# A change to a kernel

A Trainium2 kernel in raw Bass. Each change is traced through the code before it is run; then its result is given, and at the end why.

## The inputs

The reference program's inputs, by name, type and shape:

~~~text
x: float32 [4, 512, 512]
ctx_1024: float32 [4, 512, 256]
L0_attn_weight_qkv: float32 [768, 512]
L0_attn_weight_proj: float32 [512, 512]
L0_xattn_in_proj_w: float32 [512, 256]
L0_xattn_conv_w: float32 [512, 4]
L0_xattn_conv_b: float32 [512]
L0_xattn_x_proj_w: float32 [48, 512]
L0_xattn_dt_proj_w: float32 [512, 16]
L0_xattn_dt_proj_b: float32 [512]
L0_xattn_A_log: float32 [512, 16]
L0_xattn_D: float32 [512]
L0_ffn_lut: float32 [16]
L0_ffn_gate_idx: int32 [1376, 512]
L0_ffn_up_idx: int32 [1376, 512]
L0_ffn_down_idx: int32 [512, 1376]
~~~

## The kernel

This version passes the check below. Parts that the changes do not touch are left out, as marked.

~~~python
import concourse.bass as bass
from concourse import mybir
from contextlib import ExitStack
S, L, H = 4, 512, 512
QT, HD = 4, 32
DM, DI, DS, DR, TAPS = 256, 512, 16, 16, 4
P = 128
LQ = L // S
ET = DI // P
HT = H // P
CR = 4
DR_RING = 8
# ... lines 13 to 16 left out
FT = -(-F // P)
# ... lines 18 to 20 left out
def decoder_kernel(nc, xT, x, ctxT, wqkvT, wpT, ipT, chan, xpT, dtT, lut, idx, ident_c, headsum_c, spread_c,
# ... lines 22 to 32 left out
    with top:
        def sem(name, ctx=top):
            return ctx.enter_context(nc.semaphore(name))
        ident = top.enter_context(nc.sbuf_tensor("ident", [P, P], f32))
        banks = top.enter_context(nc.psum_tensor("banks", [P, 8, 512], f32))
        stats = top.enter_context(nc.sbuf_tensor("stats", [P, 4, 6], f32))
        meanvar = top.enter_context(nc.sbuf_tensor("meanvar", [P, 4, 2], f32))
        vareps = top.enter_context(nc.sbuf_tensor("vareps", [P, 4], f32))
        rstd = top.enter_context(nc.sbuf_tensor("rstd", [P, 4], f32))
        shift = top.enter_context(nc.sbuf_tensor("shift", [P, 4], f32))
        minus_half = top.enter_context(nc.sbuf_tensor("minus_half", [P, 4], f32))
        layer(nc, top, ident, banks, (stats, meanvar, vareps, rstd, shift, minus_half), xT, x, ctxT, wqkvT, wpT,
              ipT, chan, xpT, dtT, ident_c, x1_scratch, y_scratch, y2_scratch, c_scratch, lut, idx, x2_scratch,
              wd_scratch, w0_scratch, out)
def layer(nc, top, ident, banks, ln, xT, x, ctxT, wqkvT, wpT, ipT, chan, xpT, dtT, ident_c, x1_scratch,
# ... lines 48 to 50 left out
    stats, meanvar, vareps, rstd, shift, minus_half = ln
    def sem(name):
        return top.enter_context(nc.semaphore(name))
    NH = 4 * QT
    scan_buffers, row_buffers, ffn_buffers = ExitStack(), ExitStack(), ExitStack()
    with scan_buffers as ctx:
        def sb(name, shape, dt=f32):
            return ctx.enter_context(nc.sbuf_tensor(name, shape, dt))
# ... lines 59 to 89 left out
    ROW = HT * L
    with row_buffers as ctx:
        ctx.enter_context(nc.sbuf_tensor("gates_at", [P, 40], f32))
        gate_in = ctx.enter_context(nc.sbuf_tensor("gate_in", [P, 2, ROW], f32))
        rows_in = ctx.enter_context(nc.sbuf_tensor("rows_in", [P, S - 1, 2 * ROW], f32))
    with ffn_buffers as ctx:
        def sb(name, shape, dt=f32):
            return ctx.enter_context(nc.sbuf_tensor(name, shape, dt))
# ... lines 98 to 120 left out
        (ip_in, ch_in, ident_in, wqkv_in, wp_in, w_in, ctx_in, xT_in, x_in, negA_ready, setup_done, mask_ready, half_ready,
# ... lines 122 to 126 left out
         rstd_ready, mean_rstd_ready, shift_ready, x1_ready, c_stored, x1_out, y_out, ysum_out) = [sem(n) for n in (
# ... lines 128 to 132 left out
             "rstd_ready mean_rstd_ready shift_ready x1_ready c_stored x1_out y_out ysum_out").split()]
        added = [sem(f"added{r}") for r in range(GR)]
        crep_in = [sem(f"crep_in{r}") for r in range(CR)]
        UN = DS * ET
        UNITS = S * UN
        G0 = DS * S - DS // 2
        N_W = 3
        OWN_FROM = 3
        SUM_LAG = 7
# ... lines 142 to 181 left out
        ORDERED = RAMP_JOBS + [job for b in range(S) for n in range(DS) for et in range(ET) for job in jobs_of(b, n, et)]
        N_RAMP = len(RAMP_JOBS)
        BANK = [at % 8 if at < N_RAMP else NB + at % (8 - NB) for at in range(len(ORDERED))]
        bank_of = lambda job: BANK[ORDERED.index(job)]
        def group_sum(g):
            if g >= G0:
                return ysum_out, ET * (g - G0) + ET
# ... lines 189 to 206 left out
        def bank_freed(job):
            at = ORDERED.index(job)
            before = [ORDERED[i] for i in range(at) if BANK[i] == BANK[at]]
            return freed(before[-1]) if before else ()
        def ramp_freed(bank):
            return freed([ORDERED[i] for i in range(N_RAMP) if BANK[i] == bank][-1])
        flat_x2T = x2T[:].rearrange("p b s t n -> p (b s t n)")
        flat_h = hT[:].rearrange("p f n -> p (f n)")
        taken = [rows_in[:, b, :] for b in range(S - 1)] + [flat_h[:, 0:2 * ROW]]
        yb = [t[:, 0:ROW].rearrange("p (t l) -> p t l", l=L) for t in taken]
# ... lines 217 to 224 stand in the diff
        WD, HG, HTILE = FT * H, 512, FT * P
        wd = [flat_x2T[:, s * WD:(s + 1) * WD].rearrange("p (f n) -> p f n", n=H) for s in range(2)]
        hg = [[flat_x2T[:, 2 * WD + (2 * r + s) * HG:2 * WD + (2 * r + s + 1) * HG] for s in range(2)]
              for r in range(2)]
        at_lo = 2 * WD + 4 * HG
        h_hi = [w[:].rearrange("p b c n -> p (b c n)")[:, 0:HTILE].rearrange("p (f n) -> p f n", n=P) for w in wgu]
        h_lo = [flat_x2T[:, at_lo + r * HTILE:at_lo + (r + 1) * HTILE].rearrange("p (f n) -> p f n", n=P)
# ... lines 232 to 240 left out
        first_idx_in, first_lut_in, first_gap_step, first_bits_step, first_leaf_ready, first_end_ready, first_mux_ready, first_stored, first_in = [
            sem(n) for n in ("first_idx_in first_lut_in first_gap_step first_bits_step first_leaf_ready first_end_ready "
                             "first_mux_ready first_stored first_in").split()]
        x2_out = [sem(f"x2_out{b}") for b in range(S)]
        x1_in = [sem(f"x1_in{b}") for b in range(S)]
        y_in = [sem(f"y_in{b}") for b in range(S)]
# ... lines 247 to 259 stand in the diff
                 "res4_ready stat4_ready mv4_ready ve4_ready rstd4_ready shift4_ready out_ready stored").split()]
        TT = S * L // P
        GT = 4
        TB = S * L // 512
        RR = 4
        LEAF_ROLE = [0, 1, 2, 3, 1, 3, 2, 4]
# ... lines 266 to 273 left out
        BYTE_BITS = sum(1 << (shift + k) for k, shift in enumerate(SHIFTS))
        LAST = FT - 1
        SECOND = ("gate_up", 1)
        def nth_chunk(kind, f):
            if kind == "gate_up":
                return f * 2 - 2
            return f * 2 + (0 if isinstance(f, int) and f == LAST else 1)
        def side(kind, f):
            if kind == "gate_up":
                return 1
            return 1 if isinstance(f, int) and f == LAST else 0
        def loads_of(kind, f):
            if kind == "gate_up":
                return f
            return f + 1
        def wide(kind):
            return 2 * H if kind == "gate_up" else H
        def buffer(role, kind, parity):
            if role:
                return leaf[:, ROLES[parity][role], 0:wide(kind)]
            return w_gu[:].rearrange("p w n -> p (w n)") if kind == "gate_up" else w_down[:]
        def bit_of(k, kind, parity):
            return idx_sb[:, parity, 0:wide(kind)].bitcast(u8).rearrange("p (n four) -> p n four", four=4)[:, :, k]
        HALVES = [(b, (2 * h, 2 * h + 1)) for b in range(S) for h in range(2)]
# ... lines 298 to 306 left out
        with nc.Block() as block:
            @block.sync
            def _(sp):
# ... lines 310 to 331 left out
                def repeat_c(g):
                    m, n = divmod(g, DS)
# ... lines 334 to 351 left out
                def load_idx(kind, f):
                    first = 0 if kind == "gate_up" else 2 * H
                    par = side(kind, f)
                    sp.dma_start(idx_sb[:, par, 0:wide(kind)], idx[f, :, first:first + wide(kind)])\
# ... lines 356 to 358 left out
                def store_x2(b):
                    sp.wait_ge(x2_ready, b * 4 + 4)
# ... lines 361 to 364 left out
                def load_row(b):
# ... lines 366 to 368 left out
                    sp.dma_start(yb[b], y_scratch[b].rearrange("(p t) l -> p t l", p=P)).then_inc(y_in[b], 16)
# ... lines 370 to 417 left out
                sp.wait_ge(decay_ready, UNITS)
# ... lines 419 to 423 left out
                load_idx(*SECOND)
# ... lines 425 to 429 left out
                chunk_done(*SECOND)
                load_idx("gate_up", 2)
                with sp.Fori(0, LAST - 2) as f:
# ... lines 433 to 435 left out
                    chunk_done("gate_up", f + 2)
                    load_idx("gate_up", f + 3)
# ... lines 438 to 440 left out
                chunk_done("gate_up", LAST)
# ... lines 442 to 452 left out
                for t in range(TT + 2):
                    if t < TT:
                        if t >= RR:
                            sp.wait_ge(stored, (t - RR) * 16 + 16)
                        b, c = divmod(t, 4)
                        sp.dma_start(res[:, t % RR, :], x2_scratch[b, c * P:(c + 1) * P, :]).then_inc(x2_in, 16)
                        sp.wait_ge(x2_in, 16 * t + 16)
                    if t >= 2:
                        b, c = divmod(t - 2, 4)
# ... lines 462 to 465 left out
            def _(pe):
# ... lines 467 to 563 left out
                def input_transposed(k):
                    g, et = divmod(k, ET)
# ... lines 566 to 572 left out
                def state_summed(g, et):
                    if g == G0 and et == 0:
                        pe.wait_ge(res_ready, S * S)
                        pe.wait_ge(attT_ready, S * S)
                    if on_vector(g, et):
                        pe.wait_ge(scan_ready, ET * g + et + 1)
                    else:
# ... lines 580 to 588 stand in the diff
                for _ in range(WARM):
                    mm(banks[:, 7, :], state[:, 0, 0, 0:P], state[:, 0, 0, :], start=True, stop=True)
                pe.wait_ge(ip_in, 16)
                pe.wait_ge(ident_in, 16)
                for job in RAMP_JOBS:
                    do_job(job)
                for k in range(UNITS):
                    input_transposed(k)
                    for job in jobs_of(k // UN, k // ET % DS, k % ET):
# ... lines 598 to 612 stand in the diff
                        for et in range(ET):
                            last = nc.tensor.transpose(banks[:, y_bank(k, i), et * P:(et + 1) * P],
                                                       yb[b][:, et, lt * P:(lt + 1) * P], ident[:])
                        last.then_inc(yT_out, 1)
                def x2_over(k):
                    b, lts = HALVES[k]
                    pe.wait_ge(x2_ready, 2 * k + 2)
                    if k % S:
                        pe.wait_ge(x2lo_ready, 2 * k)
                    for ht in range(HT):
                        for i, lt in enumerate(lts):
                            at = ht % 2 * 2 + i
                            last = nc.tensor.transpose(banks[:, x2T_bank(k, ht // 2), at * P:(at + 1) * P],
                                                       x1b[b][:, lt, ht * P:(ht + 1) * P], ident[:])
                        if ht % 2:
                            last.then_inc(x2T_out, 1)
                def gate_up(f, par, blocks=range(TB), first=False, halves=range(2)):
                    pe.wait_ge(wlo_ready, f + 1)
                    for tb in blocks:
                        if first:
                            pe.wait_ge(x2lo_ready, 4 + 4 * tb)
                            pe.wait_ge(x1y_ready, 8 + tb // 2 * 8)
                        else:
                            pe.wait_ge(h_ready, f * 4 - 3 + tb)
                        for w in halves:
                            for t in range(HT):
                                for n, (ws, xs) in enumerate(((0, 0), (0, 1), (1, 0))):
                                    last = mm(banks[:, 2 * tb + w, :], wgu[par][:, w, ws, t * P:(t + 1) * P],
                                              x2T[:, tb, xs, t, :],
                                              start=t == 0 and n == 0, stop=t == HT - 1 and n == 2)
# ... lines 643 to 658 stand in the diff
                def down(bank, f, hi, lo):
                    rows = P if f < FT - 1 else FLAST
                    for n, (h, w) in enumerate(((hi, wd[0]), (hi, wd[1]), (lo, wd[0]))):
                        last = mm(banks[:, bank, :], h[0:rows], w[0:rows, f, :],
                                  start=f == 0 and n == 0, stop=f == FT - 1 and n == 2)
                    return last
                pe.wait_ge(h_ready, FT * 4)
# ... lines 666 to 674 left out
                def four_tiles(t0, first=False):
                    for d in range(4):
                        pe.wait_ge(hlo_ready, t0 + d - GT + 1)
                        if not first:
# ... lines 679 to 682 left out
                four_tiles(GT, first=True)
# ... lines 684 to 686 left out
            def _(act):
                A = nc.scalar.activation
# ... lines 689 to 695 left out
                A(negA[:], a_log, ACT.Exp).then_inc(negA_ready, 1)
                def keep_in(m, et):
# ... lines 698 to 701 left out
                    A(conv_in[:, et, :], banks[:, bank_of(("in", m, et)), :], ACT.Identity, bias=conv_b(et),
                      scale=conv_w(et, TAPS - 1)).then_inc(xp_ready, 1)
                def silu_u(m):
                    if m:
                        act.wait_ge(y_init, 16 * m)
                    for et in range(ET):
                        act.wait_ge(tap_ready, (TAPS - 1) * (ET * m + et + 1))
                        A(u[:, et, :], conv_in[:, et, :], ACT.Silu).then_inc(u_ready, 1)
                    nc.scalar.preload_act_table_set("natural_log_exp_and_others")
                def keep_kv(c, s):
# ... lines 712 to 715 left out
                    A(kv[:, s, :], banks[:, bank_of(("kv", c, s)), 0:2 * P], ACT.Copy).then_inc(kv_ready, 1)
                def keep_bc(m):
# ... lines 718 to 724 left out
                    A(bc_dt[0:3 * DS, :], banks[0:3 * DS, bank_of(("xp", m, 0)), :], ACT.Copy).then_inc(bc_ready, 1)
                def keep_bt(m):
                    act.wait_ge(bt_out, m + 1)
                    A(BT[:, m % 2].rearrange("p c n -> p (c n)"), banks[:, bank_of(("bt", m, 0)), 0:S * DS], ACT.Copy)\
                        .then_inc(bt_ready, 1)
                def softplus_parts(m, pair):
                    for et in pair:
# ... lines 732 to 734 left out
                        A(log_term[:, et, :], banks[:, bank_of(("dt", m, et)), :], ACT.Abs).then_inc(abs_ready, 1)
                    for et in pair:
# ... lines 737 to 739 left out
                        A(banks[:, bank_of(("expneg", m, et)), :], log_term[:, et, :], ACT.Exp, scale=-1.0)\
                            .then_inc(expneg_ready, 1)
                    for et in pair:
                        act.wait_ge(expneg_ready, ET * m + et + 1)
                        A(log_term[:, et, :], banks[:, bank_of(("expneg", m, et)), :], ACT.Ln, bias=1.0)\
                            .then_inc(log_ready, 1)
                def keep_uT(m):
                    if m >= 2:
                        act.wait_ge(scaled_ready, S * DS * (m - 1))
                    for lc in range(S):
                        act.wait_ge(uT_out, S * m + lc + 1)
                        A(duT[m % 2][:, lc, :], banks[:, bank_of(("uT", m, lc)), :], ACT.Copy).then_inc(uT_ready, 1)
                def skip_term(m):
                    act.wait_ge(xproj_out, m + 1)
                    act.wait_ge(uT_out, S * m + S)
                    for et in range(ET):
                        A(u[:, et, :], u[:, et, :], ACT.Copy, scale=skip_d(et)).then_inc(skip_ready, 1)
                def exp_scores(c):
                    act.wait_ge(sub_ready, c + 1)
                    A(prob[:], prob[:], ACT.Exp, scale=float(HD) ** -0.5).then_inc(exp_ready, 1)
                def keep_attT(c, s):
# ... lines 761 to 763 left out
                    if s:
                        A(attT[:, s].rearrange("p t l -> p (t l)"), banks[:, bank_of(("att", c, s)), :], ACT.Copy)\
                            .then_inc(attT_ready, 1)
                    else:
                        A(attT[:, 0, 0, :], banks[:, bank_of(("att", c, s)), 0:LQ], ACT.Copy).then_inc(attT_ready, 1)
                def normalized(c):
                    act.wait_ge(shift_ready, c + 1)
                    for s in range(S):
                        A(x_at(c)[:, s, :], x_at(c)[:, s, :], ACT.Identity, bias=shift[:, s:s + 1], scale=rstd[:, s:s + 1])\
                            .then_inc(x1_ready, 1)
                def scale_input(g):
                    m, n = divmod(g, DS)
# ... lines 776 to 782 left out
                    for lc in range(S):
                        A(scaled[:, g % SR, lc, :], duT[m % 2][:, lc, :], ACT.Copy, scale=BT[:, m % 2, lc, n:n + 1])\
                            .then_inc(scaled_ready, 1)
                def decays(g):
                    m, n = divmod(g, DS)
                    for et in range(ET):
# ... lines 789 to 795 left out
                        A(decay[:, k % DR_RING, :], delta[m % 2][:, et, :], ACT.Exp, scale=negA[:, et, n:n + 1])\
# ... lines 797 to 802 left out
                for j in (6, 7):
                    A(first_leaf(j), first_bit(0), ACT.Identity, bias=first_table[:, 2 * j:2 * j + 1],
                      scale=first_gap[:, j:j + 1]).then_inc(first_end_ready, 1)
# ... lines 806 to 866 left out
                def gates(b):
                    act.wait_ge(x1_in[b], 16)
                    act.wait_ge(x1_ready, S * S)
                    if b >= 2:
                        act.wait_ge(dbu_out, UNITS)
                    A(gate[b][:, 0:3, :], x1b[b][:, 0:3, :], ACT.Silu).then_inc(gate_ready, 1)
# ... lines 873 to 886 stand in the diff
                        act.wait_ge(x2T_out, 2 * k + j + 1)
                        A(x2T[:, b, 0, 2 * j:2 * j + 2, h * 2 * P:(h + 1) * 2 * P],
                          banks[:, x2T_bank(k, j), :].rearrange("p (t n) -> p t n", t=2), ACT.Copy)\
                            .then_inc(x2hi_ready, 1)
                def leaves(kind, f, js=range(7)):
                    q, parity = nth_chunk(kind, f), side(kind, f)
                    first = isinstance(f, int) and f == 0
                    act.wait_ge(bits_ready, q + 1)
                    for j in js:
                        if j == 0:
                            if not first and kind == "gate_up":
                                act.wait_ge(wlo_ready, f)
                            elif not first:
                                act.wait_ge(wd_stored, f * 16)
                        elif j in LEAF_AFTER:
                            act.wait_ge(mux_ready, q * 7 + LEAF_AFTER[j])
                        elif not (kind == "gate_up" and isinstance(f, int) and f == 1):
                            act.wait_ge(mux_ready, q * 7 - 7 + LEAF_AFTER_LAST[j])
                        A(buffer(LEAF_ROLE[j], kind, parity), bit_of(0, kind, parity), ACT.Identity,
                          bias=table[:, 2 * j:2 * j + 1], scale=table_gap[:, j:j + 1]).then_inc(leaf_ready, 1)
                def high_part(f, par):
                    if isinstance(f, int) and f == 0:
                        act.wait_ge(first_in, 16)
                    else:
                        act.wait_ge(mux_ready, nth_chunk("gate_up", f) * 7 + 7)
                    if not isinstance(f, int) or f >= 2:
                        act.wait_ge(gate_up_out, f * 4 - 4)
                    A(wgu[par][:, :, 0, :], w_gu[:], ACT.Copy).then_inc(whi_ready, 1)
                def silus(f, tb):
                    act.wait_ge(gate_up_out, f * 4 + tb + 1)
                    if not isinstance(f, int) or f or tb >= 2:
                        act.wait_ge(h_ready, f * 4 + tb - 1)
                    A(silu[:, tb % 2, :], banks[:, 2 * tb, :], ACT.Silu).then_inc(silu_ready, 1)
                early, late = range(4), range(4, 7)
# ... lines 921 to 940 stand in the diff
                def tile(f, par):
                    leaves("down", f)
                    if not isinstance(f, int):
                        silus(f, 0)
                    if isinstance(f, int):
                        silus(f, 2)
                        silus(f, 3)
                    leaves("gate_up", f + 2, early)
                    if not isinstance(f, int):
                        silus(f, 1)
                    leaves("gate_up", f + 2, late)
# ... lines 952 to 959 left out
                for f in (LAST - 1, LAST):
                    leaves("down", f)
# ... lines 962 to 965 left out
                for f in range(FT):
                    act.wait_ge(wd_in[f % 3], 16 * (f // 3 + 1))
                    A(wd[0][:, f, :], w_ring[f % 3], ACT.Copy).then_inc(wdhi_ready, 1)
                    if f >= 2:
                        act.wait_ge(group_step, f - 1)
                    A(hg[f % 2][0], hT[:, f, 0:GT * P], ACT.Copy).then_inc(hghi_ready, 1)
                for what, t in ORDER:
                    if what == "split":
                        if t >= GT + 2:
                            act.wait_ge(down_out, t - 1)
                        A(h_hi[t % 2], hT[:, :, t * P:(t + 1) * P], ACT.Copy).then_inc(hhi_ready, 1)
                    else:
                        act.wait_ge(shift4_ready, t + 1)
                        A(res[:, t % RR, :], res[:, t % RR, :], ACT.Identity, bias=shift[:, t % 4:t % 4 + 1],
                          scale=rstd[:, t % 4:t % 4 + 1]).then_inc(out_ready, 1)
            @block.vector
            def _(dve):
                V = nc.vector
                def earlier_taps(m, et):
                    dve.wait_ge(xp_ready, ET * m + et + 1)
                    for back in range(1, TAPS):
                        if back > 1:
                            dve.wait_ge(tap_ready, (TAPS - 1) * (ET * m + et) + back - 1)
                        V.scalar_tensor_tensor(conv_in[:, et, back:], banks[:, bank_of(("in", m, et)), 0:L - back],
                                               conv_w(et, TAPS - 1 - back), conv_in[:, et, back:], ALU.mult, ALU.add)\
                            .then_inc(tap_ready, 1)
                def head_products(c, i):
# ... lines 993 to 1001 left out
                    V.tensor_tensor(buf[:, 0:i + 1, :].rearrange("p j (t d) -> p j t d", d=P),
                                    banks[:, bank_of(("q", c, i)), :].rearrange("p (t d) -> p t d", d=P).unsqueeze(1)
                                    .to_broadcast(shape),
                                    kv[:, 0:i + 1, 0:P].unsqueeze(2).to_broadcast(shape), ALU.mult)\
# ... lines 1006 to 1042 left out
                def du_product(m, lc):
                    dve.wait_ge(uT_ready, S * m + lc + 1)
                    dve.wait_ge(deltaT_out, S * m + lc + 1)
                    V.tensor_tensor(duT[m % 2][:, lc, :], banks[:, bank_of(("dT", m, lc)), :], duT[m % 2][:, lc, :],
                                    ALU.mult)\
                        .then_inc(duT_ready, 1)
                def residual(c, s):
# ... lines 1050 to 1059 left out
                    V.bn_aggr(meanvar[:, s, :], stats[:, s, :]).then_inc(mv_ready, 1)
                def scan(k):
                    g, et = divmod(k, ET)
# ... lines 1063 to 1068 left out
                    if on_vector(g, et):
                        V.tensor_tensor_scan(banks[:, k % NB, :], decay[:, k % DR_RING, :], banks[:, k % NB, :], 0.0,
                                             ALU.mult, ALU.add).then_inc(scan_kept, 1)
                        dve.wait_ge(scan_kept, own_count(g))
                        dve.wait_ge(crep_in[g % CR], 16 * (g // CR) + 16)
                        V.tensor_tensor(state[:, g % GR, et, :], banks[:, k % NB, :], crep[:, g % CR, :], ALU.mult)\
                            .then_inc(scan_ready, 1)
                        return
                    V.tensor_tensor_scan(state[:, g % GR, et, :], decay[:, k % DR_RING, :], banks[:, k % NB, :], 0.0,
                                         ALU.mult, ALU.add).then_inc(scan_ready, 1)
                def spread_bits(kind, f):
# ... lines 1080 to 1082 left out
                    V.tensor_scalar(words, words, float(SPREAD), None, ALU.mult).then_inc(spread_ready, 1)
# ... lines 1084 to 1087 left out
                def select(kind, f, steps=range(7), then=None):
                    q, parity = nth_chunk(kind, f), side(kind, f)
                    for m in steps:
                        kept, other, bit = MUX[m]
                        dve.wait_ge(leaf_ready, q * 7 + MUX_LEAVES[m])
                        if m == 0:
                            dve.wait_ge(bits_ready, q + 1)
                        if m == 4:
                            dve.wait_ge(leaf7_ready, q + 1)
                        if m in MUX_AFTER:
                            dve.wait_ge(mux_ready, q * 7 + MUX_AFTER[m])
                        V.memset(wait_here[:, m:m + 1], 0.0)
                        V.copy_predicated(buffer(kept, kind, parity), bit_of(bit, kind, parity),
                                          buffer(other, kind, parity)).then_inc(mux_ready, 1)
                        if m == 2 and then:
                            spread_bits(*then)
                        if m == 3 and then:
                            single_bits(*then)
                def gate_y(b):
                    dve.wait_ge(gate_ready, 2 * b + 2)
                    if b < S - 1:
                        dve.wait_ge(odd_in[b], 16)
                    else:
                        dve.wait_ge(decay_ready, UNITS)
                        dve.wait_ge(dbu_out, UNITS)
                    if b == S - 1:
                        for et in range(ET):
                            dve.wait_ge(ysum_out, ET * (DS * S - G0) + et + 1)
# ... lines 1116 to 1122 stand in the diff
                        dve.wait_ge(shift_ready, S)
                        dve.wait_ge(x1_ready, S * S)
                    dve.wait_ge(x1_in[b], 16)
                    for i, lt in enumerate(lts):
                        dve.wait_ge(yT_out, 2 * k + i + 1)
                        V.tensor_tensor(x1b[b][:, lt, :], banks[:, y_bank(k, i), :], x1_tile(b, lt), ALU.add)\
                            .then_inc(x1y_ready, 1)
                    for i, lt in enumerate(lts):
                        dve.wait_ge(x1y_ready, 2 * k + i + 1)
                        V.bn_stats(stats[:, lt, :], x1b[b][:, lt, :]).then_inc(stat2_ready, 1)
                    for i, lt in enumerate(lts):
                        dve.wait_ge(stat2_ready, 2 * k + i + 1)
# ... lines 1135 to 1150 stand in the diff
                                        banks[:, x2T_bank(k, j), :].rearrange("p (t n) -> p t n", t=2),
                                        x2T[:, b, 0, 2 * j:2 * j + 2, h * 2 * P:(h + 1) * 2 * P].bitcast(f32),
                                        ALU.subtract).then_inc(x2lo_ready, 1)
                def inner(f, tb):
                    dve.wait_ge(silu_ready, f * 4 + tb + 1)
                    V.tensor_tensor(hT[:, f, tb * 512:(tb + 1) * 512], silu[:, tb % 2, :],
                                    banks[:, 2 * tb + 1, :], ALU.mult).then_inc(h_ready, 1)
# ... lines 1158 to 1172 left out
                for et in range(ET):
                    earlier_taps(0, et)
                    if et == 0:
                        dve.wait_ge(first_idx_in, 16)
                        V.tensor_scalar(first_words, first_words, float(SPREAD), None, ALU.mult).then_inc(first_bits_step, 1)
# ... lines 1178 to 1182 left out
                V.tensor_scalar(negA[:], negA[:], -1.0, None, ALU.mult).then_inc(setup_done, 1)
# ... lines 1184 to 1203 left out
                for b in range(S):
                    more = b + 1 < S
                    m = c = b + 1
                    for n in range(DS):
                        for et in range(ET):
                            at = (n, et)
                            scan(UN * b + ET * n + et)
                            if b == 0 and at == (0, 1):
                                row_inverse(0)
                            if more:
                                if at in TAPS_AT:
                                    earlier_taps(m, TAPS_AT[at])
                                if at in QK_AT:
                                    head_products(c, QK_AT[at])
                                if at in SUMS_AT:
                                    head_sums(c, SUMS_AT[at])
                                if at in ((9, 0), (11, 0)):
                                    softplus(m, (0, 1) if n == 9 else (2, 3))
                                if at in DU_AT:
                                    du_product(m, DU_AT[at])
                                if at == (12, 3):
                                    row_maximum(c)
                                if at == (14, 2):
                                    row_inverse(c)
                            res_at = RES_AT if more else LAST_RES_AT
                            if at in res_at:
                                residual(b, res_at[at])
                def second_gap():
                    dve.wait_ge(lut_in, 16)
                    pairs = table[:].rearrange("p (j two) -> p j two", two=2)
                    V.tensor_tensor(table_gap[:], pairs[:, :, 1], pairs[:, :, 0], ALU.subtract).then_inc(diff_ready, 1)
                    dve.wait_ge(diff_ready, 1)
# ... lines 1236 to 1274 stand in the diff
                        inner(f, 2)
                        inner(f, 3)
                    else:
                        inner(f, 0)
                    select("gate_up", f + 2, range(3), then=("down", f + 1))
                    if not isinstance(f, int):
                        inner(f, 1)
                    select("gate_up", f + 2, range(3, 6), then=("down", f + 1))
                    if not isinstance(f, int):
                        inner(f, 2)
                    select("gate_up", f + 2, (6,))
# ... lines 1286 to 1291 left out
                for f in (LAST - 1, LAST):
                    select("down", f, then=("down", LAST) if f < LAST else None)
# ... lines 1294 to 1302 left out
                for what, t in ORDER:
# ... lines 1304 to 1316 left out
                    V.bn_aggr(meanvar[:, j, :], stats[:, j, :]).then_inc(mv4_ready, 1)
                    dve.wait_ge(mv4_ready, t + 1)
                    V.tensor_scalar(vareps[:, j:j + 1], meanvar[:, j, 1:2], EPS, None, ALU.add)\
                        .then_inc(ve4_ready, 1)
                    dve.wait_ge(rstd4_ready, t + 1)
                    V.scalar_tensor_tensor(shift[:, j:j + 1], meanvar[:, j, 0:1], -1.0, rstd[:, j:j + 1],
                                           ALU.mult, ALU.mult).then_inc(shift4_ready, 1)
            @block.gpsimd
            def _(pool):
                G = nc.gpsimd
                def softmax_difference(c):
# ... lines 1328 to 1330 left out
                    G.tensor_tensor(prob[:], score[:], rowmax[:].unsqueeze(2).to_broadcast([P, S, S, NH]),
                                    ALU.subtract).then_inc(sub_ready, 1)
                def softmax_quotient(c):
                    pool.wait_ge(inv_ready, c + 1)
                    G.tensor_tensor(prob[:], prob[:], rowinv[:].unsqueeze(2).to_broadcast([P, S, S, NH]), ALU.mult)\
                        .then_inc(prob_ready, 1)
                def weighted_values(c, at):
                    i, j = PV[at]
                    buf = prod_a if i in (3, 1) else prod_b
                    if at == 0:
# ... lines 1341 to 1344 left out
                    G.tensor_tensor(buf[:, j, :].rearrange("p (t g d) -> p t g d", t=QT, d=HD),
# ... lines 1346 to 1348 left out
                                    .to_broadcast(shape), ALU.mult).then_inc(pv_step, 1)
                def output_product(k):
                    g, et = divmod(k, ET)
# ... lines 1352 to 1356 left out
                    G.tensor_tensor(state[:, g % GR, et, :], state[:, g % GR, et, :], crep[:, g % CR, :], ALU.mult)\
                        .then_inc(hc_ready, 1)
                def add_group(g):
                    b, n = divmod(g, DS)
# ... lines 1361 to 1368 left out
                def add_odd_sum(b):
                    last = min(DS * b + DS, G0)
# ... lines 1371 to 1374 left out
                def add_odd_to_row(b):
                    pool.wait_ge(y_in[b], 16)
                    pool.wait_ge(*group_sum(DS * b + DS - 1))
                    pool.dma_start(taken[b][:, 0:ROW], y2_rows[:, b], accum_op=ALU.add).then_inc(odd_in[b], 16)
                def norm_factors(c):
                    pool.wait_ge(mv_ready, S * c + S)
                    G.tensor_scalar(vareps[:], meanvar[:, :, 1], EPS, None, ALU.add).then_inc(ve_ready, 1)
# ... lines 1382 to 1384 left out
                    G.tensor_tensor(rstd[:], vareps[:], minus_half[:], ALU.pow).then_inc(rstd_ready, 1)
                    pool.wait_ge(rstd_ready, c + 1)
                    G.tensor_tensor(shift[:], meanvar[:, :, 0], rstd[:], ALU.mult).then_inc(mean_rstd_ready, 1)
                    pool.wait_ge(mean_rstd_ready, c + 1)
                    G.tensor_scalar(shift[:], shift[:], -1.0, None, ALU.mult).then_inc(shift_ready, 1)
                G.memset(state[:, 0, 0, :], 0.0).then_inc(zeros_ready, 1)
                G.memset(minus_half[:], -0.5).then_inc(half_ready, 1)
# ... lines 1392 to 1394 left out
                G.tensor_tensor(first_gap, first_pairs[:, :, 1], first_pairs[:, :, 0], ALU.subtract).then_inc(first_gap_step, 1)
                pool.wait_ge(first_gap_step, 1)
                G.tensor_scalar(first_gap, first_gap, 0.5, None, ALU.mult).then_inc(first_gap_step, 1)
                pool.wait_ge(first_gap_step, 2)
                pool.wait_ge(first_bits_step, 2)
                for j in range(6):
                    G.tensor_tensor(first_wait[:, 8 + j:9 + j], minus_half[:, 0:1], minus_half[:, 0:1], ALU.add)
                    G.tensor_scalar(first_leaf(j), first_bit(0), first_gap[:, j:j + 1], first_table[:, 2 * j:2 * j + 1],
                                    ALU.mult, ALU.add).then_inc(first_leaf_ready, 1)
                ODD_AT = {(13, 0): 0, (13, 3): 1, (14, 2): 2}
                softmax_difference(0)
                for b in range(S):
                    more = b + 1 < S
                    c = b + 1
                    for n in range(DS):
                        for et in range(ET):
                            at = (n, et)
                            k = UN * b + ET * n + et
                            output_product(k)
                            if et == 1 and ET <= k < ET * G0 + ET:
# ... lines 1415 to 1420 left out
                            if at in ((2, 3), (3, 0)):
                                weighted_values(b, 7 + n - 2)
                            if more:
                                if at == (12, 3):
                                    softmax_difference(c)
                                elif at == (14, 2):
                                    softmax_quotient(c)
                            if not more and at == (11, 3):
                                add_odd_sum(b)
                            if not more and at in ODD_AT:
                                add_odd_to_row(ODD_AT[at])
                            if at == ((15, 2) if more else (7, 1)):
                                norm_factors(b)
                def stage2_rstd(k):
                    b, lts = HALVES[k]
                    cols = slice(lts[0], lts[-1] + 1)
                    pool.wait_ge(ve2_ready, k + 1)
                    pool.wait_ge(*((x2_ready, 2 * k - 2) if k >= 2 else (x1_ready, S * S)))
                    G.tensor_tensor(rstd[:, cols], vareps[:, cols], minus_half[:, cols], ALU.pow)\
                        .then_inc(rstd2_ready, 1)
                def last_leaf(kind, f):
                    q, parity = nth_chunk(kind, f), side(kind, f)
                    pool.wait_ge(bits_ready, q + 1)
                    if not (kind == "gate_up" and isinstance(f, int) and f == 1):
                        pool.wait_ge(mux_ready, q * 7)
                    G.tensor_tensor(pool_wait_here[:, 1:2], minus_half[:, 0:1], minus_half[:, 0:1], ALU.add)
                    G.tensor_scalar(buffer(4, kind, parity), bit_of(0, kind, parity), table_gap[:, 7:8],
                                    table[:, 14:15], ALU.mult, ALU.add).then_inc(leaf7_ready, 1)
                def low_part(f, par):
# ... lines 1450 to 1459 stand in the diff
                stage2_rstd(7)
                def tile(f, par):
                    last_leaf("down", f)
                    low_part(f + 1, par)
                    last_leaf("gate_up", f + 2)
                tile(0, 1)
# ... lines 1466 to 1471 left out
                for what, t in ORDER:
                    if what == "norm":
# ... lines 1474 to 1477 left out
                        G.tensor_tensor(rstd[:, j:j + 1], vareps[:, j:j + 1], minus_half[:, j:j + 1], ALU.pow)\
                            .then_inc(rstd4_ready, 1)
def kernel(**inputs):
# ... lines 1481 to 1495 left out
    gate_up = [tiles(arr(n)).transpose(0, 2, 1).reshape(FT, HT, P, P).transpose(0, 2, 1, 3).reshape(FT, P, H)
# ... lines 1497 to 1507 left out
    arrays = {
# ... lines 1509 to 1518 left out
        "idx": np.concatenate(gate_up + [down], axis=2),
# ... lines 1520 to 1533 left out
~~~

## The check

Each version is built for the chip and then run in the instruction-level simulator with its race detector on. The run must end, and the outputs must be finite and agree with the reference within bounds. A version can fail by a data race, a semaphore race, a deadlock, NaN or inf, wrong values, a read of memory that it has not written, or a refusal by the build. The simulator fills memory that was never written with NaN and refuses most reads of bytes that still belong to an earlier tile. The race detector takes semaphore waits and drains, with what follows from them, as order. Queue order serves between TensorE's matmuls and transposes, except in the row-tile case below; on another engine it does not order a compute instruction's write after an earlier compute instruction's read, whatever the distance. It also counts as data races, when nothing orders them, two engines on one PSUM bank and 32-partition quadrant, reads included; two matmuls from different row tiles of one tiling mode into one bank and quadrant; and two Pool instructions in which different Q7 cores both read or both write the same 16 partitions, the cores being counted from each operand's start partition. A wait on an engine's compute instruction covers its earlier compute instructions. Most reads of SBUF or PSUM bytes last written under another tensor's name are refused, padding included.

## Change 1, to the kernel above

~~~diff
--- before.py
+++ after.py
@@ -217,8 +217,10 @@
         x1b = [t[:, ROW:2 * ROW].rearrange("p (t h) -> p t h", h=H) for t in taken]
         gate = [gate_in[:, 0, :], gate_in[:, 1, :], flat_h[:, 3 * ROW:4 * ROW], flat_h[:, 2 * ROW:3 * ROW]]
         gate = [t.rearrange("p (t h) -> p t h", h=H) for t in gate]
-        GATED = {0: 1, 1: 2, 2: 3, 3: 7}
-        row_gated = lambda b: (gated, GATED[b])
+        def half_gated(k):
+            if k < 2:
+                return gated, k + 1
+            return (pool_gated, k - 1) if k < 6 else (gated, 2 + ET)
         y_last = leaf[:, 2:4, :].rearrange("p r (t l) -> p (r t) l", l=L)
         def x1_tile(b, lt):
             return x1b[b][:, lt, :] if lt < 3 else x_last[:, b, :]
@@ -247,13 +249,13 @@
         odd_in = [sem(f"odd_in{b}") for b in range(S - 1)]
         idx_in = [sem(f"idx_in{c}") for c in range(2)]
         wd_in = [sem(f"wd_in{r}") for r in range(3)]
-        (gate_ready, gated, yT_out, x1y_ready, stat2_ready, mv2_ready, ve2_ready, rstd2_ready,
+        (gate_ready, gated, pool_gated, mean_ready, yT_out, x1y_ready, stat2_ready, mv2_ready, ve2_ready, rstd2_ready,
          shift2_ready, x2_ready, x2T_out, x2hi_ready, x2lo_ready, lut_in, gap_ready, bits_ready,
          spread_ready, diff_ready, leaf_ready, leaf7_ready, mux_ready, whi_ready, wlo_ready, wd_stored, gate_up_out, silu_ready,
          h_ready, wdhi_ready, wdlo_ready, hghi_ready, hglo_ready, group_step, hhi_ready, hlo_ready, down_out, x2_in,
          res4_ready, stat4_ready, mv4_ready, ve4_ready, rstd4_ready, shift4_ready, out_ready, stored) = [
              sem(n) for n in (
-                 "gate_ready gated yT_out x1y_ready stat2_ready mv2_ready ve2_ready rstd2_ready "
+                 "gate_ready gated pool_gated mean_ready yT_out x1y_ready stat2_ready mv2_ready ve2_ready rstd2_ready "
                  "shift2_ready x2_ready x2T_out x2hi_ready x2lo_ready lut_in gap_ready bits_ready "
                  "spread_ready diff_ready leaf_ready leaf7_ready mux_ready whi_ready wlo_ready wd_stored gate_up_out silu_ready "
                  "h_ready wdhi_ready wdlo_ready hghi_ready hglo_ready group_step hhi_ready hlo_ready down_out x2_in "
@@ -580,9 +582,9 @@
                         pe.wait_ge(hc_ready, pool_count(g - 1) + et + 1)
                     mm(banks[:, NB + et, :], ident[:], state[:, g % GR, et, :], start=g == G0, stop=False)\
                         .then_inc(ysum_out, 1)
-                def rest_summed():
+                def rest_summed(ets):
                     pe.wait_ge(y_in[S - 1], 16)
-                    for et in range(ET):
+                    for et in ets:
                         mm(banks[:, NB + et, :], ident[:], y_last[:, et, :], start=False, stop=True)\
                             .then_inc(ysum_out, 1)
                 pe.wait_ge(zeros_ready, 1)
@@ -598,15 +600,15 @@
                         do_job(job)
                     if k - SUM_LAG >= ET * G0:
                         state_summed(*divmod(k - SUM_LAG, ET))
-                for k in range(UNITS - SUM_LAG, UNITS):
+                for k in range(UNITS - SUM_LAG, UNITS - 2):
                     state_summed(*divmod(k, ET))
                 def y_over(k):
                     b, lts = HALVES[k]
                     if k == 0:
                         pe.wait_ge(scan_ready, UNITS)
                     elif k == S:
-                        pe.wait_ge(gated, GATED[S - 1])
-                    pe.wait_ge(*row_gated(b))
+                        pe.wait_ge(*half_gated(2 * S - 1))
+                    pe.wait_ge(*half_gated(k))
                     for i, lt in enumerate(lts):
                         if k % S:
                             pe.wait_ge(x1y_ready, 2 * k - 1 + i)
@@ -643,16 +645,21 @@
                         if 1 in halves:
                             last.then_inc(gate_up_out, 1)
                 y_over(0)
-                rest_summed()
+                for k in range(UNITS - 2, UNITS):
+                    state_summed(*divmod(k, ET))
                 y_over(1)
+                rest_summed((0, 1))
                 y_over(2)
                 for k in range(2 * S):
                     x2_over(k)
+                    if k == 0:
+                        rest_summed((2, 3))
                     if k + 3 < 2 * S:
                         y_over(k + 3)
-                    if 3 <= k < 7:
-                        gate_up(0, 0, ((k - 3) // 2,), first=True, halves=((k - 3) % 2,))
-                gate_up(0, 0, (2, 3), first=True)
+                    if 2 <= k < 7:
+                        gate_up(0, 0, ((k - 2) // 2,), first=True, halves=((k - 2) % 2,))
+                gate_up(0, 0, (2,), first=True, halves=(1,))
+                gate_up(0, 0, (3,), first=True)
                 with pe.Fori(1, FT - 1, 2) as f:
                     gate_up(f, 1)
                     gate_up(f + 1, 0)
@@ -873,14 +880,19 @@
                     A(gate[b][:, 3, :], x1_tile(b, 3), ACT.Silu).then_inc(gate_ready, 1)
                 def norm_apply(k):
                     b, lts = HALVES[k]
-                    act.wait_ge(shift2_ready, k + 1)
+                    act.wait_ge(mean_ready, k + 1)
+                    act.wait_ge(rstd2_ready, k + 1)
                     for i, lt in enumerate(lts):
+                        A(shift[:, lt:lt + 1], shift[:, lt:lt + 1], ACT.Copy, scale=rstd[:, lt:lt + 1])\
+                            .then_inc(shift2_ready, 1)
+                    for i, lt in enumerate(lts):
+                        act.wait_ge(shift2_ready, 2 * k + i + 1)
                         A(x1b[b][:, lt, :], x1b[b][:, lt, :], ACT.Identity, bias=shift[:, lt:lt + 1],
                           scale=rstd[:, lt:lt + 1]).then_inc(x2_ready, 1)
                 def x2T_hi(k):
                     b, h = divmod(k, 2)
                     if k == 0:
-                        act.wait_ge(*row_gated(0))
+                        act.wait_ge(*half_gated(1))
                     elif h == 0:
                         act.wait_ge(x2_out[b - 1], 16)
                     for j in range(2):
@@ -921,20 +933,22 @@
                 gates(0)
                 gates(1)
                 gates(2)
+                norm_apply(0)
+                x2T_hi(0)
+                norm_apply(1)
                 gates(3)
+                x2T_hi(1)
                 high_part(0, 0)
-                norm_apply(0)
-                WITH_HALF = {2: (0,), 3: (1,), 4: (2,), 5: (3,), 6: (4,)}
-                for k in range(2 * S):
+                norm_apply(2)
+                act.wait_ge(ysum_out, ET * (DS * S - G0) + ET)
+                WITH_HALF = {2: (0,), 3: (1,), 4: (2,), 5: (3,), 6: (4,), 7: (5, 6)}
+                for k in range(2, 2 * S):
                     x2T_hi(k)
+                    if k + 1 < 2 * S:
+                        norm_apply(k + 1)
                     if k == 2:
                         act.wait_ge(gap_ready, 1)
-                        act.wait_ge(ysum_out, ET * (DS * S - G0) + ET)
-                    if k in WITH_HALF:
-                        leaves(*SECOND, WITH_HALF[k])
-                    if k + 1 < 2 * S:
-                        norm_apply(k + 1)
-                leaves(*SECOND, (5, 6))
+                    leaves(*SECOND, WITH_HALF[k])
                 silus(0, 0)
                 silus(0, 1)
                 high_part(1, 1)
@@ -1116,7 +1130,9 @@
                             V.tensor_tensor(yb[b][:, et, :], banks[:, NB + et, :], gate[b][:, et, :], ALU.mult)\
                                 .then_inc(gated, 1)
                     else:
-                        V.tensor_tensor(yb[b], yb[b], gate[b], ALU.mult).then_inc(gated, 1)
+                        for at in (slice(0, 2 * P), slice(2 * P, 4 * P)):
+                            V.tensor_tensor(yb[b][:, :, at], yb[b][:, :, at], gate[b][:, :, at], ALU.mult)\
+                                .then_inc(gated, 1)
                 def norm_stats(k):
                     b, lts = HALVES[k]
                     if k == 0:
@@ -1135,16 +1151,14 @@
                         V.bn_aggr(meanvar[:, lt, :], stats[:, lt, :]).then_inc(mv2_ready, 1)
                     dve.wait_ge(mv2_ready, 2 * k + 2)
                     cols = slice(lts[0], lts[-1] + 1)
+                    if k >= 2:
+                        dve.wait_ge(x2_ready, 2 * k - 2)
                     V.tensor_scalar(vareps[:, cols], meanvar[:, cols, 1], EPS, None, ALU.add).then_inc(ve2_ready, 1)
-                def norm_shift(k):
-                    cols = slice(HALVES[k][1][0], HALVES[k][1][-1] + 1)
-                    dve.wait_ge(rstd2_ready, k + 1)
-                    V.scalar_tensor_tensor(shift[:, cols], meanvar[:, cols, 0], -1.0, rstd[:, cols],
-                                           ALU.mult, ALU.mult).then_inc(shift2_ready, 1)
+                    V.tensor_scalar(shift[:, cols], meanvar[:, cols, 0], -1.0, None, ALU.mult).then_inc(mean_ready, 1)
                 def x2T_lo(k):
                     b, h = divmod(k, 2)
                     if k == 0:
-                        dve.wait_ge(*row_gated(1))
+                        dve.wait_ge(*half_gated(3))
                     for j in range(2):
                         dve.wait_ge(x2hi_ready, 2 * k + j + 1)
                         V.tensor_tensor(x2T[:, b, 1, 2 * j:2 * j + 2, h * 2 * P:(h + 1) * 2 * P],
@@ -1236,39 +1250,29 @@
                     V.tensor_scalar(table_gap[:], table_gap[:], 0.5, None, ALU.mult).then_inc(gap_ready, 1)
                 gate_y(0)
                 norm_stats(0)
-                gate_y(1)
                 norm_stats(1)
-                norm_shift(0)
-                gate_y(2)
                 norm_stats(2)
-                norm_shift(1)
                 x2T_lo(0)
+                norm_stats(3)
                 gate_y(3)
-                norm_stats(3)
-                norm_shift(2)
+                x2T_lo(1)
                 second_gap()
-                x2T_lo(1)
                 spread_bits(*SECOND)
                 norm_stats(4)
                 single_bits(*SECOND)
-                norm_shift(3)
                 x2T_lo(2)
                 for k in range(5, 2 * S):
                     norm_stats(k)
-                    norm_shift(k - 1)
                     x2T_lo(k - 2)
                     if k > 5:
                         select(*SECOND, (k - 6,))
-                norm_shift(7)
+                x2T_lo(6)
                 select(*SECOND, (2,), then=("down", 0))
-                x2T_lo(6)
+                x2T_lo(7)
                 select(*SECOND, (3,), then=("down", 0))
-                x2T_lo(7)
-                select(*SECOND, (4,))
+                select(*SECOND, (4, 5, 6))
                 inner(0, 0)
-                select(*SECOND, (5,))
                 inner(0, 1)
-                select(*SECOND, (6,))
                 def tile(f):
                     select("down", f, then=("gate_up", f + 2))
                     if isinstance(f, int):
@@ -1450,10 +1454,21 @@
                     pool.wait_ge(whi_ready, f + 1)
                     G.tensor_tensor(wgu[par][:, :, 1, :], w_gu[:], wgu[par][:, :, 0, :].bitcast(f32),
                                     ALU.subtract).then_inc(wlo_ready, 1)
+                def gate_half(k):
+                    b, h = divmod(k, 2)
+                    at = slice(h * 2 * P, h * 2 * P + 2 * P)
+                    pool.wait_ge(gated, 2)
+                    pool.wait_ge(gate_ready, 2 * b + 2)
+                    pool.wait_ge(odd_in[b], 16)
+                    G.tensor_tensor(yb[b][:, :, at], yb[b][:, :, at], gate[b][:, :, at], ALU.mult)\
+                        .then_inc(pool_gated, 1)
+                gate_half(2)
                 for k in range(3):
                     stage2_rstd(k)
+                    gate_half(k + 3)
+                stage2_rstd(3)
                 low_part(0, 0)
-                for k in range(3, 7):
+                for k in range(4, 7):
                     stage2_rstd(k)
                 pool.wait_ge(gap_ready, 1)
                 last_leaf(*SECOND)
~~~

### Trace

1. Hunks in order.
- `half_gated` replaces `row_gated`: halves 0 and 1 use `gated`, 2 to 5 use `pool_gated`, 6 and 7 use `gated` 6.
- New semaphores `pool_gated` and `mean_ready`.
- `rest_summed(ets)` is split. The last two `state_summed` calls move behind `y_over(0)`.
- PE order: first-chunk `gate_up` halves start at k = 2 instead of 3.
- ACT: `norm_apply` forms shift in place; `norm_apply` and `x2T_hi` are interleaved with `gates(3)`.
- DVE: row 0 is gated in two halves, rows 1 and 2 leave DVE, `norm_shift` goes, and `norm_stats` also writes `shift`.
- Pool: `gate_half(2..5)` gates rows 1 and 2.

2. Gate counts. DVE increments `gated` twice for row 0 and ET = 4 times for row 3, so the final value is 6 = `2 + ET`. Pool increments `pool_gated` for halves 2, 3, 4, 5, giving 1 to 4 = k - 1. `y_over(0)` waits `gated` 1 and reads columns of lt 0 and 1, which is `slice(0, 2 * P)`, the first half. `y_over(3)` waits `pool_gated` 2 and reads columns 256 to 511 of `yb[1]`, which `gate_half(3)` writes. The counts agree.

3. Operands of `gate_half`. All are SBUF, 128 partitions from partition 0, so each Q7 core stays on its own partitions and no PSUM is touched. `odd_in[b]` at 16 follows the accumulating DMA into `yb[b]`. `gate_ready` at 2b+2 is 4 and 6, and `gates(b)` issues two increments per row. Both inputs are written first.

4. Does `x2T` overwrite a gate still being read? ROW is 4·512 = 2048. `gate_in` plus `rows_in` is 2 + 6 ROWs, and `x2T` is 4·2 ROWs. The waits fit `gate[0]` under `x2T[:, 0, 0]` and `gate[1]` under `x2T[:, 0, 1]`. `x2T_hi(0)` waits `half_gated(1)`, `gated` 2, so both DVE reads of `gate[0]` are over. `x2T_lo(0)` waits `half_gated(3)`, `pool_gated` 2, so both Pool reads of `gate[1]` are over. For b ≥ 1, `act.wait_ge(*half_gated(1))` gives way to `x2_out[b - 1]`, which follows the row's completion. Closed.

5. Small columns, two halves apart. Columns of half k repeat those of k-2.
- `vareps` and `shift`: DVE now waits `x2_ready` 2k-2, all of `norm_apply(k-2)`. That call had waited `rstd2_ready` k-1, so the Pool read of `vareps` and the ACT reads of `shift` are both finished.
- `rstd`: Pool waits the same count in `stage2_rstd`.
- `meanvar`: `bn_aggr` precedes the new wait, but DVE has just waited its own `stat2_ready`, which covers its earlier reads.
- For k = 0, `dve.wait_ge(shift_ready, S)` and `x1_ready` S·S cover the attention layer's use of `shift`.

6. ACT shift. `ACT.Copy` with a `[P,1]` scale is an ordinary ACTIVATE operand. Its inputs come after `mean_ready` k+1 and `rstd2_ready` k+1. Both increments per half bring `shift2_ready` to 2k+2, and each Identity waits 2k+i+1. The value (-mean)·rstd is the old one. Legal and ordered.

7. Accumulator banks. Do the transposes between the partial sums clear bits of `banks[:, NB + et]`? The formula of `y_bank` and `x2T_bank` is left out, but the old code shows the separation: `y_over(0)` to `y_over(2)` and `x2_over(0)` could run before `gate_y(3)` read the sums, since `y_over(4)` is the first to wait for it and DVE's old `x2T_lo(0)` preceded it. `y_over(3)` likewise waited only `gated` 2 and `x1y_ready` 5 and 6. Those banks therefore differ from the live sums. `y_over(4)` still waits `half_gated(7)`, `gated` 6. `ysum_out`: 32 from G0 = 56 to 63, then 33 to 36 in et order; `gate_y(3)` waits 33 to 36. Closed.

8. Early `gate_up`. k = 2, 3 write banks 0, 1 after `x2lo_ready` 4 and `x1y_ready` 8; k = 4, 5 write banks 2, 3 after 8 and 8; k = 6 writes bank 4 after 12 and 16. `y_over` reuses its banks after `x1y_ready` of the preceding half, and `x2_over` after `x2lo_ready`, with no such wait at k = 4. This is the pattern of a pair each, switched at half 4. `x1y_ready` 8 frees the first y pair, `x2lo_ready` 8 the first x2T pair, and 16 the second y pair; each matches the bank written. `gate_up_out` increments only with half 1, so tb 0, 1, 2, 3 still count 1 to 4. The exact map is unseen.

9. Deadlock, first trips. PE: `y_over(0)`, sums, `y_over(1)`, `rest (0,1)`, `y_over(2)`, `x2_over(0)`, `rest (2,3)`, `y_over(3)`, `x2_over(1)`, `y_over(4)`. `y_over(2)` needs `pool_gated` 1, which needs only `gates(1)` and `gated` 2. `x2_over(0)` needs `norm_apply(0)`, which needs Pool's `stage2_rstd(0)`, right after `gate_half(2)`. `norm_stats(3)` needs `x2_ready` 4 and `y_over(3)`; `norm_apply(1)` precedes `gates(3)` on ACT, so it arrives. `gate_y(3)` then needs `gates(3)` and `rest (2,3)`, both already behind nothing later. `y_over(4)` follows.

10. Middle and last trips. `norm_stats(4)` needs `x2_ready` 6: `norm_apply(2)` needs `high_part(0, 0)`, `rstd2_ready` 3 and `mean_ready` 3, all earlier. ACT's `ysum_out` 36 comes from PE before `x2_over(1)`. `norm_stats(5)` needs `norm_apply(3)`, placed before ACT's wait for `gap_ready`, and `second_gap` precedes it on DVE. `gate_up` at k = 2 needs `wlo_ready` 1: Pool's `low_part(0, 0)` needs `stage2_rstd(3)` with `x2_ready` 4, available. `norm_stats(7)` needs `x2_ready` 12 from `norm_apply(5)`, at ACT k = 4. At PE k = 6, `x1y_ready` 16 comes from `norm_stats(7)`, whose `y_over(7)` was issued at k = 4. No cycle.

11. `SECOND` leaves. ACT gives leaf 0 at k = 2 through leaf 4 at k = 6, then 5 and 6. Leaf 6 reuses role 2, so it can need the third select; DVE runs `select (2,)` after `x2T_lo(6)` and before `x2T_lo(7)`, without needing ACT beyond `x2T_hi(6)` and the early leaves. `MUX_LEAVES` is left out; roles 0 to 3 are filled by k = 5. `y_last` lies in `leaf`: ACT has waited `ysum_out` 36, and Pool's `last_leaf` waits `gap_ready`, which follows `gate_y(3)`. `inner(0, 0)` after all selects only delays.

12. Delayed `state_summed(63, 2..3)`. Does something overwrite `state` first? `gates(0)` and `gates(1)` write `gate_in` with no printed `ysum_out` wait in either version, and `high_part(0, 0)` comes later than before. Nothing printed newly depends on `yT_out` 1 as proof that the sums are over. Some sync-queue waits are unseen; no printed line fails.

13. Weighing. No fault is found. The riskiest new access is DVE's `x2T_lo(0)` writing over `gate[1]`, which Pool now reads; `dve.wait_ge(*half_gated(3))` closes it. Next is the early `gate_up` into bank 0, closed by `x1y_ready` 8. The residue is the unseen bank map and sync order. A pass is expected.

Verdict before the run: it passes the check (chance of passing: 80 in 100).

### Result

The version passed the check.

## Why change 1 passed

A near version failed with a data race:

~~~text
RaceCondition: Single-core race (core 0)
WRITE(vareps) without proper synchronization with prior op READ(vareps) which is Pool instruction #382, but this WRITE is only synchronized with Pool instructions through #381.
Prior Instruction I-8376 :  PL TensorTensor wait:S[x1_ready]>=16 out=[dt.float32@rstd_set:[[4, 128], [1, 2]]] in=[dt.float32@vareps_set:[[4, 128], [1, 2]], dt.float32@minus_half_set:[[4, 128], [1, 2]]] op=AluOpType.pow  update:S[rstd2_ready]++1
[cut]
~~~

From that version to this one:

~~~diff
--- before.py
+++ after.py
@@ -1152,7 +1152,7 @@
                     dve.wait_ge(mv2_ready, 2 * k + 2)
                     cols = slice(lts[0], lts[-1] + 1)
-                    V.tensor_scalar(vareps[:, cols], meanvar[:, cols, 1], EPS, None, ALU.add).then_inc(ve2_ready, 1)
                     if k >= 2:
                         dve.wait_ge(x2_ready, 2 * k - 2)
+                    V.tensor_scalar(vareps[:, cols], meanvar[:, cols, 1], EPS, None, ALU.add).then_inc(ve2_ready, 1)
                     V.tensor_scalar(shift[:, cols], meanvar[:, cols, 0], -1.0, None, ALU.mult).then_inc(mean_ready, 1)
                 def x2T_lo(k):
~~~

The change could most easily have broken at the small per-row columns. Half k reuses the columns of half k-2: `HALVES` gives tiles 0, 1 or 2, 3. DVE writes `vareps[:, cols]` for half k, while Pool's `stage2_rstd(k-2)` reads the same columns with `ALU.pow`. Those are different engines, so only a semaphore orders the write after the read.

In the passing version `dve.wait_ge(x2_ready, 2 * k - 2)` stands before the `vareps` write. `x2_ready` reaches 2k-2 when `norm_apply(k-2)` ends, and that call waited `rstd2_ready` k-1, which the Pool read increments on completion. The read is therefore over.

The near version wrote `vareps` first and waited afterwards. The message names the pair's memory and the read: a Pool pow with `wait:S[x1_ready]>=16`, 2 columns of `vareps`, `update:S[rstd2_ready]++1`. The `x1_ready` wait belongs to k = 0 or 1 in `stage2_rstd`, so the write is likely that of `norm_stats(2)` or `norm_stats(3)`. DVE was synchronized with Pool only through #381, one short of #382.

The rule, that a write after another engine's read needs a wait, comes from the message and from the Trainium skill's overview, which says engines synchronize only through semaphores.

Before the change, `norm_shift(k-2)` preceded `norm_stats(k)` and waited `rstd2_ready` k-1; removing it removed that order.

On a chip. No chip run of this version is shown, and a pass in the simulator leaves that open.

The trace in hindsight. Step 5 decided it: it found the column reuse, named the new `x2_ready` wait and tied it to the finished Pool read of `vareps`.

Step 13 ranks `x2T_lo(0)` as riskiest, while the near version broke at step 5's place.

Step 9's "both already behind nothing later" is loose but names no wrong value.

Step 9's "needs only `gates(1)` and `gated` 2" leaves out the `odd_in[1]` wait of `gate_half(2)`, which step 3 names and an earlier Pool DMA satisfies, so no deadlock follows. 

Steps 7 and 8 rested on the left-out bank formulas, step 11 on `MUX_LEAVES`, step 12 on unseen sync waits. The pass settles these for the simulator's check.

To carry over. When a change removes an instruction whose wait also ordered a later write after another engine's read, check that a replacement wait stands before every such write, not merely before the newly added one.
